# A change to a kernel

A Trainium2 kernel in Tile for eight cores. Each change is traced through the code before it is run; then its result is given, and at the end why.

## The inputs

From the reference program:

~~~python
kernel_name = 'mk_flamingo_gated_d1_seqx_r8_330a80'
~~~

The reference program's inputs, by name, type and shape, before any split over the cores:

~~~text
x: bfloat16 [8, 128, 128]
ctx_1024: bfloat16 [8, 128, 128]
g_xattn: bfloat16 [1]
g_ffn: bfloat16 [1]
L0_xattn_Wq: bfloat16 [128, 128]
L0_xattn_Wk: bfloat16 [128, 128]
L0_xattn_Wv: bfloat16 [128, 128]
L0_xattn_Wo: bfloat16 [128, 128]
L0_ffn_ln_gamma: bfloat16 [128]
L0_ffn_ln_beta: bfloat16 [128]
L0_ffn_router_w: bfloat16 [8, 128]
L0_ffn_gate_up_w: bfloat16 [8, 768, 128]
L0_ffn_down_w: bfloat16 [8, 128, 384]
L0_ffn_shared_gate_up_w: bfloat16 [256, 128]
L0_ffn_shared_down_w: bfloat16 [128, 128]
~~~

## The kernel

This version passes the check below.

~~~python
import concourse.bass as bass
import concourse.tile as tile
from concourse import mybir
from concourse.libnrt import (
    PhysicalAddress,
    get_dma_mask_from_physical,
    logical_to_physical_core_id,
)
F32 = mybir.dt.float32
F32R = mybir.dt.float32r
BF16 = mybir.dt.bfloat16
U32 = mybir.dt.uint32
ACT = mybir.ActivationFunctionType
ALU = mybir.AluOpType
AX = mybir.AxisListType
B = 8
S = 128
D = 128
E = 8
EPS = 1e-5
NEG = -1e9
SCALE = 8 ** -0.5
FOLD = float((1.0 + EPS) ** -0.5)
def input_shard_spec():
    return {
        "x": (("core_a", "core_b", "hbm"), None, None),
        "ctx_1024": (("core_a", "core_b", "hbm"), None, None),
    }
def kernel(tc: tile.TileContext, ins: dict, outs: list) -> None:
    nc = tc.nc
    out = outs[0]
    s, g, sp = nc.scalar, nc.gpsimd, nc.sync
    with tc.sbuf_pool(name="cst", bufs=1) as cst, tc.psum_pool(name="ps", bufs=1) as ps:
        def bank(tag, shape, dt, name):
            return ps.tile(shape, dt, name=name, tag=tag)
        def sb(shape, dt, name):
            return cst.tile(shape, dt, name=name)
        GROUPS = ((1, 2, 3, 4), (5, 6, 7))
        recv = [sb([32 * len(rs), 512], BF16, f"recv{i}") for i, rs in enumerate(GROUPS)]
        mine = sb([128, 128], BF16, "mine")
        with tc.manual_schedule():
            _compute(tc, ins, nc, bank, sb, mine)
        arrived = [tc.alloc_semaphore(f"arrived{i}") for i in range(2)]
        gathered = [tc.alloc_semaphore(f"gathered{i}") for i in range(2)]
        sent = tc.alloc_semaphore("sent")
        with tc.tile_critical(done={(gathered[0], 1): [recv[0]], (gathered[1], 1): [recv[1], mine]}):
            for arm in g.switch_core_id(n=128):
                rank = arm.logical % 8
                root = PhysicalAddress.from_phys(
                    logical_to_physical_core_id(arm.logical - rank, arm.node_id_4), arm.pa.node_id)
                total = [0, 0]
                for i, rs in enumerate(GROUPS):
                    for k, r in enumerate(rs):
                        src = PhysicalAddress.from_phys(
                            logical_to_physical_core_id(arm.logical - rank + r, arm.node_id_4), arm.pa.node_id)
                        m = get_dma_mask_from_physical(src.phys, root.phys)
                        total[i] += 4 * m.bit_count()
                        if r == rank:
                            for a in range(4):
                                g.remote_dma(
                                    recv[i][32 * k:32 * k + 32, 128 * a:128 * a + 128], mine[32 * a:32 * a + 32, :],
                                    remote_sem=arrived[i], local_sem=sent,
                                    pid=root.pnc, routing_id=root.rid, dma_engine_mask=m)
                            for t, sem in zip(recv, gathered):
                                g.memset(t[:].bitcast(F32), 0.0).then_inc(sem, 1)
                            g.wait_ge(sent, 4 * m.bit_count())
                if rank == 0:
                    for i in range(2):
                        g.wait_ge(arrived[i], total[i])
                        g.nop().then_inc(gathered[i], 1)
        s.dma_start(out=out[0].rearrange("(p a) d -> a p d", a=4), in_=mine[:])
        for i, rs in enumerate(GROUPS):
            sp.dma_start(out=out[rs[0]:rs[-1] + 1].rearrange("r (p a) d -> (r p) (a d)", a=4), in_=recv[i][:])
def _compute(tc, ins, nc, bank, sb, mine):
    v, s, g, pe, sp = nc.vector, nc.scalar, nc.gpsimd, nc.tensor, nc.sync
    x_sb = sb([128, 128], BF16, "x_sb")
    ctx_sb = sb([128, 128], BF16, "ctx_sb")
    wq = sb([128, 128], BF16, "wq")
    wk_ = sb([128, 128], BF16, "wk_")
    wv = sb([128, 128], BF16, "wv")
    wo = sb([128, 128], BF16, "wo")
    rw = sb([8, 128], BF16, "rw")
    vecs = sb([128, 4], BF16, "vecs")
    gb = sb([128, 128], BF16, "gb")
    brow = sb([1, 128], BF16, "brow")
    sp.dma_start(out=x_sb[:], in_=ins["x"][0])
    s.dma_start(out=ctx_sb[:], in_=ins["ctx_1024"][0])
    s.preload_act_table_set("natural_log_exp_and_others")
    s.dma_start(out=rw[:], in_=ins["L0_ffn_router_w"][:, :])
    sp.dma_start(out=wk_[:], in_=ins["L0_xattn_Wk"][:, :])
    sp.dma_start(out=wv[:], in_=ins["L0_xattn_Wv"][:, :])
    with nc.allow_non_contiguous_dma(reason="per-partition vectors"):
        sp.dma_start(out=vecs[:, 0:1], in_=ins["L0_ffn_ln_gamma"][:].unsqueeze(1))
    dif = sb([128, 128], F32, "dif")
    g.iota(dif[:], pattern=[[1, 128]], base=0, channel_multiplier=-1, allow_small_or_imprecise_dtypes=True)
    g.dma_start(out=wq[:], in_=ins["L0_xattn_Wq"][:, :])
    with nc.allow_non_contiguous_dma(reason="per-partition vectors"):
        g.dma_start(out=vecs[:, 2:3], in_=ins["g_xattn"][:].partition_broadcast(128))
        g.dma_start(out=vecs[:, 3:4], in_=ins["g_ffn"][:].partition_broadcast(128))
        g.dma_start(out=wo[:], in_=ins["L0_xattn_Wo"][:, :])
        g.dma_start(out=vecs[:, 1:2], in_=ins["L0_ffn_ln_beta"][:].unsqueeze(1))
        g.dma_start(out=gb[:], in_=ins["L0_ffn_ln_gamma"][:].partition_broadcast(128))
        g.dma_start(out=brow[:], in_=ins["L0_ffn_ln_beta"][:].unsqueeze(0))
    guT = sb([128, 1, 6144], BF16, "guT")
    sguT = sb([128, 1, 256], BF16, "sguT")
    dnT = sb([128, 3, 1024], BF16, "dnT")
    sdnT = sb([128, 1, 128], BF16, "sdnT")
    gu = ins["L0_ffn_gate_up_w"][:, :, :].rearrange("e f d -> (e f) d")
    dn = ins["L0_ffn_down_w"][:, :, :].rearrange("e d f -> (e d) f")
    for kind, i in (("h", 0), ("g", 0), ("d", 0), ("g", 1), ("g", 2), ("g", 3), ("s", 0), ("d", 1)):
        if kind == "g":
            sp.dma_start_transpose(out=guT[:, :, 1536 * i:1536 * i + 1536], in_=gu[1536 * i:1536 * i + 1536, :])
        elif kind == "d":
            sp.dma_start_transpose(out=dnT[:, :, 512 * i:512 * i + 512], in_=dn[512 * i:512 * i + 512, :])
        elif kind == "h":
            sp.dma_start_transpose(out=sguT[:], in_=ins["L0_ffn_shared_gate_up_w"][:, :])
        else:
            sp.dma_start_transpose(out=sdnT[:], in_=ins["L0_ffn_shared_down_w"][:, :])
    epst = sb([128, 1], F32, "epst")
    ident = sb([128, 128], BF16, "ident")
    neg_ident = sb([128, 128], BF16, "neg_ident")
    perm = sb([128, 128], BF16, "perm")
    mask_qk = sb([128, 128], BF16, "mask_qk")
    mask_kq = sb([128, 128], BF16, "mask_kq")
    sel = sb([128, 4], F32, "sel")
    vf = sb([128, 4, 4, 8], F32, "vf")
    vxp = sb([128, 2, 4, 160], BF16, "vxp")
    ones_e = sb([128, 4, 32], BF16, "ones_e")
    ones_r = sb([1, 128], BF16, "ones_r")
    oner = sb([1, 128], F32, "oner")
    epsr = sb([1, 1], F32, "epsr")
    identr = sb([128, 128], F32R, "identr")
    gbf = sb([128, 128], F32, "gbf")
    xw = sb([128, 144], F32R, "xw")
    v.memset(epst[:], EPS)
    v.memset(ones_r[:], 1.0)
    v.memset(oner[:], 1.0)
    v.memset(epsr[:], (128.0 * EPS * EPS / (1.0 + EPS)) ** 0.5)
    dif_p = dif[:].rearrange("k (p a) -> k a p", a=4)
    v.tensor_scalar(
        out=perm[:].rearrange("k (a p) -> k a p", a=4), in0=dif_p, scalar1=0.0, scalar2=None, op0=ALU.is_equal)
    v.tensor_scalar(out=mask_qk[:], in0=dif[:], scalar1=0.0, scalar2=NEG, op0=ALU.is_gt, op1=ALU.mult)
    v.tensor_scalar(out=ident[:], in0=dif[:], scalar1=0.0, scalar2=None, op0=ALU.is_equal)
    v.tensor_scalar(
        out=mask_kq[:].rearrange("k (a p) -> k a p", a=4), in0=dif_p, scalar1=0.0, scalar2=NEG,
        op0=ALU.is_lt, op1=ALU.mult)
    v.tensor_scalar(out=neg_ident[:], in0=ident[:], scalar1=-1.0, scalar2=None, op0=ALU.mult)
    v.tensor_scalar(out=xw[:, 0:128], in0=ident[:], scalar1=-1.0 / 128, scalar2=None, op0=ALU.add)
    v.tensor_reduce(
        out=sel[:].unsqueeze(2), in_=ident[:].rearrange("p (g j c) -> p j g c", g=4, j=4),
        axis=AX.XY, op=ALU.max)
    v.memset(ones_e[:], 0.0)
    for b in range(4):
        v.memset(ones_e[:, b, 8 * b:8 * b + 8], 1.0)
    v.memset(vxp[:, :, :, 0:128], 0.0)
    io = sb([128, 8], F32, "io")
    g.iota(io[:], pattern=[[1, 8]], base=0, channel_multiplier=0, allow_small_or_imprecise_dtypes=True)
    g.tensor_copy(out=identr[:], in_=ident[:])
    g.remote_dma_hostgen_rebase()
    sps = []
    for gi in range(4):
        t = bank(f"A{gi}", [128, 4, 128], F32, f"sps{gi}")
        pe.matmul(t[:], lhsT=perm[:], rhs=mask_qk[:].unsqueeze(1).to_broadcast([128, 4, 128]), start=True, stop=False)
        sps.append(t)
    stp = {}
    ST_BANK = {0: "B0", 1: "B2", 2: "B3", 3: "B1"}
    def st_bank(gi):
        stp[gi] = bank(ST_BANK[gi], [128, 4, 128], F32, f"stp{gi}")
    def st_mask(gi, j0=0, j1=4):
        pe.matmul(
            stp[gi][:, j0:j1, :], lhsT=ident[:],
            rhs=mask_kq[:].unsqueeze(1).to_broadcast([128, j1 - j0, 128]), start=j0 == 0, stop=False)
    def keep_warm(t, n):
        for _ in range(n):
            pe.matmul(t[:, 0, :], lhsT=ident[:], rhs=mask_qk[:], start=True, stop=True)
    pcw = bank("B0", [128, 2, 128], BF16, "pcw")
    pwq = bank("B1", [128, 128], BF16, "pwq")
    pxn = bank("B2", [128, 128], F32, "pxn")
    pk = bank("B3", [128, 4, 128], F32, "pk")
    st = sb([128, 6], F32, "st")
    mv = sb([128, 2], F32, "mv")
    rstd = sb([128, 1], F32, "rstd")
    xn = sb([128, 128], BF16, "xn")
    cT = sb([128, 2, 128], BF16, "cT")
    wqT = sb([128, 128], BF16, "wqT")
    wvT = sb([128, 128], BF16, "wvT")
    wo_p = sb([128, 128], F32R, "wo_p")
    ow = sb([128, 392], F32R, "ow")
    vecf = sb([128, 2], F32, "vecf")
    rwT = sb([128, 8], F32R, "rwT")
    rwTg = sb([128, 8], F32R, "rwTg")
    betb = sb([128, 128], F32R, "betb")
    xnT = sb([128, 128], BF16, "xnT")
    kx = sb([128, 4, 128], BF16, "kx")
    qT = sb([128, 128], BF16, "qT")
    tg = sb([128, 2], F32, "tg")
    v.bn_stats(out=st[:], in_=x_sb[:])
    v.bn_aggr(out=mv[:], in_=st[:])
    s.activation(out=rstd[:], in_=mv[:, 1:2], func=ACT.Ln, bias=epst[:])
    s.activation(out=rstd[:], in_=rstd[:], func=ACT.Exp, scale=-0.5)
    v.tensor_scalar(out=xn[:], in0=x_sb[:], scalar1=mv[:, 0:1], scalar2=rstd[:], op0=ALU.subtract, op1=ALU.mult)
    pe.transpose(pcw[:, 0, :], ctx_sb[:], ident[:])
    keep_warm(pk, 1)
    pe.transpose(pcw[:, 1, :], wk_[:], ident[:])
    s.copy(out=cT[:], in_=pcw[:])
    keep_warm(pk, 1)
    pe.transpose(pwq[:], wq[:], ident[:])
    s.copy(out=wqT[:], in_=pwq[:])
    keep_warm(pk, 2)
    prw = bank("B0", [128, 8], F32, "prw")
    pe.matmul(prw[:], lhsT=rw[:], rhs=ident[0:8, 0:8], start=True, stop=True)
    s.copy(out=rwT[:], in_=prw[:])
    pe.matmul(pxn[:], lhsT=xn[:], rhs=perm[:], start=True, stop=True)
    pe.matmul(pk[:, 0, :], lhsT=cT[:, 1, :], rhs=cT[:, 0, :], start=True, stop=True)
    s.copy(out=xnT[:], in_=pxn[:])
    v.tensor_tensor(
        out=kx[:],
        in0=pk[:, 0, :].unsqueeze(1).to_broadcast([128, 4, 128]),
        in1=sel[:].unsqueeze(2).to_broadcast([128, 4, 128]),
        op=ALU.mult,
    )
    pwv = bank("B1", [128, 128], BF16, "pwv")
    pe.transpose(pwv[:], wv[:], ident[:])
    s.copy(out=wvT[:], in_=pwv[:])
    st_bank(0)
    st_mask(0, 0, 3)
    pq = bank("B2", [128, 128], F32, "pq")
    pe.matmul(pq[:], lhsT=wqT[:], rhs=xnT[:], start=True, stop=True)
    st_mask(0, 3, 4)
    st_bank(3)
    st_mask(3, 0, 3)
    s.activation(out=tg[:], in_=vecs[:, 2:4], func=ACT.Exp, scale=2.0)
    s.copy(out=qT[:], in_=pq[:])
    v.tensor_scalar(out=tg[:], in0=tg[:], scalar1=1.0, scalar2=None, op0=ALU.add)
    v.reciprocal(out=tg[:], in_=tg[:])
    v.tensor_scalar(out=tg[:], in0=tg[:], scalar1=-2.0, scalar2=1.0, op0=ALU.mult, op1=ALU.add)
    v.tensor_scalar(
        out=wo_p[:].rearrange("p (j g c) -> p j g c", g=4, j=4),
        in0=wo[:].rearrange("p (g j c) -> p j g c", g=4, j=4), scalar1=tg[:, 0:1], scalar2=None, op0=ALU.mult)
    pv_ = bank("B3", [128, 128], F32, "pv_")
    pe.matmul(pv_[:], lhsT=cT[:, 0, :], rhs=wvT[:], start=True, stop=True)
    s.copy(out=vf[:], in_=pv_[:].rearrange("p (g j c) -> p j g c", g=4, j=4))
    vhi = vxp[:, 0].rearrange("p j (g c) -> p j g c", c=40)[:, :, :, 0:8]
    vlo = vxp[:, 1].rearrange("p j (g c) -> p j g c", c=40)[:, :, :, 0:8]
    g.tensor_copy(out=vecf[:], in_=vecs[:, 0:2])
    g.tensor_scalar(out=vecf[:, 0:1], in0=vecf[:, 0:1], scalar1=FOLD, scalar2=None, op0=ALU.mult)
    g.tensor_tensor(out=rwTg[:], in0=rwT[:], in1=vecf[:, 0:1].to_broadcast([128, 8]), op=ALU.mult)
    g.tensor_copy(out=betb[:], in_=vecf[:, 1:2].to_broadcast([128, 128]))
    g.tensor_copy(out=vhi, in_=vf[:])
    g.tensor_tensor(out=vlo, in0=vf[:], in1=vhi, op=ALU.subtract)
    mrow = sb([128, 16], BF16, "mrow")
    pT = sb([128, 16, 128], BF16, "pT")
    for gi in range(4):
        r = slice(32 * gi, 32 * gi + 32)
        pe.matmul(sps[gi][:], lhsT=qT[r, :], rhs=kx[r], start=False, stop=True, tile_position=(32 * gi, 0))
    st_mask(3, 3, 4)
    st_bank(1)
    st_mask(1)
    st_bank(2)
    st_mask(2)
    for j in range(4):
        for gi in range(4):
            r = slice(32 * gi, 32 * gi + 32)
            pe.matmul(
                stp[gi][:, j, :], lhsT=kx[r, j, :], rhs=qT[r, :], start=False, stop=False,
                tile_position=(32 * gi, 0))
    HALVES = {gi: [(0, 4)] for gi in range(4)}
    for gi in range(4):
        for j0, j1 in HALVES[gi]:
            v.tensor_reduce(
                out=mrow[:, 4 * gi + j0:4 * gi + j1], in_=sps[gi][:, j0:j1, :], axis=AX.X, op=ALU.max)
    def sub_max_pe(gi, j0=0, j1=4):
        for j in range(j0, j1):
            h = 4 * gi + j
            pe.matmul(
                stp[gi][:, j, :], lhsT=mrow[:, h:h + 1].to_broadcast([128, 128]), rhs=neg_ident[:],
                start=False, stop=j == 3)
    def sub_max_act(gi, j0=0, j1=4):
        s.activation(
            out=pT[:, 4 * gi + j0:4 * gi + j1, :], in_=stp[gi][:, j0:j1, :], func=ACT.Exp, scale=SCALE)
    def sub_max(gi):
        for half in HALVES[gi]:
            sub_max_pe(gi, *half)
            sub_max_act(gi, *half)
    den = bank("A1", [128, 128], F32, "den")
    num = bank("A2", [128, 128], F32, "num")
    acc = bank("A3", [128, 128], F32, "acc")
    def pv(gi):
        for part in range(3):
            for j in range(4):
                r = slice(32 * j, 32 * j + 32)
                p = pT[:, 4 * gi + j, :]
                if part == 0:
                    pe.matmul(
                        den[r, :], lhsT=ones_e[:, gi, :], rhs=p, start=gi == 0, stop=gi == 3,
                        tile_position=(0, 32 * j))
                else:
                    pe.matmul(
                        num[r, :], lhsT=vxp[:, part - 1, j, 32 * gi:32 * gi + 32], rhs=p,
                        start=gi == 0 and part == 1, stop=gi == 3 and part == 2, tile_position=(0, 32 * j))
    htg = sb([128, 2], F32, "htg")
    sub_max_pe(0)
    pwc = bank("A0", [128, 16], F32, "pwc")
    pe.matmul(pwc[:, 0:8], lhsT=xw[:, 0:128], rhs=rwTg[:], start=True, stop=True)
    pe.matmul(pwc[:, 8:16], lhsT=betb[:], rhs=rwT[:], start=True, stop=True)
    sub_max_act(0)
    s.copy(out=xw[:, 128:144], in_=pwc[:])
    g.tensor_scalar(out=htg[:], in0=tg[:, 1:2].to_broadcast([128, 2]), scalar1=0.5, scalar2=None, op0=ALU.mult)
    g.tensor_scalar(out=gbf[:], in0=gb[:], scalar1=FOLD, scalar2=None, op0=ALU.mult)
    sub_max(1)
    sub_max(2)
    pwo = bank("A0", [128, 392], F32, "pwo")
    pe.matmul(pwo[:, 0:136], lhsT=wo_p[:], rhs=xw[:, 0:136], start=True, stop=True)
    pe.matmul(pwo[:, 136:264], lhsT=x_sb[:], rhs=perm[:], start=True, stop=True)
    pe.matmul(pwo[:, 264:392], lhsT=wo_p[:], rhs=identr[:], start=True, stop=True)
    sub_max(3)
    pv(0)
    pv(1)
    pv(2)
    s.copy(out=ow[:, 0:264], in_=pwo[:, 0:264])
    warm = bank("B0", [128, 4, 128], F32, "warm")
    pv(3)
    x1v = bank("B2", [128, 129], F32, "x1v")
    x1 = bank("B1", [128, 136], F32, "x1")
    pe.matmul(acc[:], lhsT=perm[:], rhs=x_sb[:], start=True, stop=False)
    pe.matmul(x1v[:, 128:129], lhsT=oner[:], rhs=epsr[:], start=True, stop=False)
    pe.matmul(x1v[:, 0:128], lhsT=ow[:, 136:264], rhs=xw[:, 0:128], start=False, stop=False)
    pe.matmul(x1[:], lhsT=ow[:, 136:264], rhs=xw[:, 0:136], start=True, stop=False)
    keep_warm(warm, 5)
    oT = sb([128, 128], F32R, "oT")
    oTb = sb([128, 128], BF16, "oTb")
    owb = sb([128, 128], BF16, "owb")
    g.tensor_copy(out=owb[:], in_=ow[:, 0:128])
    lden = sb([128, 128], F32, "lden")
    rden = sb([128, 128], F32, "rden")
    s.activation(out=lden[:], in_=den[:], func=ACT.Ln)
    s.activation(out=rden[:], in_=lden[:], func=ACT.Exp, scale=-1.0)
    v.tensor_tensor(out=oTb[:], in0=num[:], in1=rden[:], op=ALU.mult)
    v.tensor_tensor(out=oT[:], in0=num[:], in1=rden[:], op=ALU.mult)
    s.copy(out=ow[:, 264:392], in_=pwo[:, 264:392])
    sq = sb([128, 129], F32, "sq")
    var = sb([128, 1], F32, "var")
    rs = sb([128, 1], F32, "rs")
    xg = sb([128, 128], BF16, "xg")
    drs = sb([128, 128], BF16, "drs")
    lg = sb([128, 8], F32, "lg")
    mx = sb([128, 8], F32, "mx")
    nT = sb([128, 128], BF16, "nT")
    sdnS = sb([128, 128], BF16, "sdnS")
    pn = bank("A2", [128, 128], F32, "pn")
    pe.matmul(x1v[:, 0:128], lhsT=oTb[:], rhs=owb[:], start=False, stop=True)
    s.activation(out=sq[:], in_=x1v[:], func=ACT.Square, accum_out=var[:])
    pe.matmul(x1[:], lhsT=oT[:], rhs=ow[:, 0:136], start=False, stop=True)
    v.tensor_tensor(out=xg[:], in0=x1[:, 0:128], in1=gbf[:], op=ALU.mult)
    pe.matmul(acc[:], lhsT=oT[:], rhs=ow[:, 264:392], start=False, stop=False)
    pe.matmul(pn[:], lhsT=brow[:], rhs=ones_r[:], start=True, stop=False)
    s.activation(out=rs[:], in_=var[:], func=ACT.Ln, scale=1.0 / 128)
    s.activation(out=rs[:], in_=rs[:], func=ACT.Exp, scale=-0.5)
    s.preload_act_table_set("silu_and_others")
    keep_warm(warm, 8)
    v.tensor_scalar(out=drs[:], in0=ident[:], scalar1=rs[:], scalar2=None, op0=ALU.mult)
    pe.matmul(pn[:], lhsT=xg[:], rhs=drs[:], start=False, stop=True)
    v.scalar_tensor_tensor(
        out=lg[:], in0=x1[:, 128:136], scalar=rs[:], in1=xw[:, 136:144], op0=ALU.mult, op1=ALU.add)
    v.max(out=mx[:], in_=lg[:])
    v.tensor_copy(out=nT[:], in_=pn[:])
    order = [(e, b) for e in range(6) for b in range(3)] + [(6, b) for b in range(3)] + [(8, 0)] + [(7, b) for b in range(3)]
    steps, at = [], 0
    for n in (2, 4, 4, 4, 4, 4, 3):
        steps.append(order[at:at + n])
        at += n
    last = {e: max(i for i, st_ in enumerate(steps) for x in st_ if x[0] == e) for e in range(9)}
    ypa = bank("A1", [128, 4, 128], F32, "ypa")
    gps, ups, hs, sgs, ybf = {}, {}, {}, {}, {}
    dc = sb([128, 6, 128], BF16, "dc")
    comb = sb([128, 8], F32, "comb")
    comw = sb([128, 1], BF16, "comw")
    cbb = sb([128, 128], BF16, "cbb")
    nTw = sb([128, 128], BF16, "nTw")
    def proj(i, half):
        if i >= len(steps):
            return
        n = len(steps[i])
        tag = ("B2", "B1", "A0")[i % 3] if half == 0 else ("B3", "B0", "A2", "B3", "B0", "B1", "B3")[i]
        t = bank(tag, [128, n, 128], F32, f"gu{half}_{i}")
        for k, (e, b) in enumerate(steps[i]):
            if e == 8:
                w = sguT[:, 0, 128 * half:128 * half + 128]
            else:
                c0 = e * 768 + half * 384 + b * 128
                w = guT[:, 0, c0:c0 + 128]
            rhs = nTw[:] if half and e == 7 else nT[:]
            pe.matmul(t[:, k, :], lhsT=w, rhs=rhs, start=True, stop=True)
        (ups if half else gps)[i] = t
    def silu(i):
        if i >= len(steps):
            return
        sgs[i] = sb([128, len(steps[i]), 128], F32, f"sg{i}")
        s.activation(out=sgs[i][:], in_=gps[i][:], func=ACT.Silu)
    def hmul(i):
        hs[i] = sb([128, len(steps[i]), 128], BF16, f"h{i}")
        v.tensor_tensor(out=hs[i][:], in0=ups[i][:], in1=sgs[i][:], op=ALU.mult)
    yps = {0: ypa}
    SLOT = {0: (0, 0), 1: (0, 1), 2: (1, 0), 3: (1, 1), 4: (0, 2), 5: (2, 0), 6: (1, 2)}
    def yslot(e):
        b, k = SLOT[e]
        return yps[b][:, k, :]
    def down(i, stop=False):
        n = len(steps[i])
        for k, (e, b) in enumerate(steps[i]):
            if e >= 7:
                w = sdnS[:] if e == 8 else dnT[:, b, e * 128:e * 128 + 128]
                pe.matmul(acc[:], lhsT=hs[i][:, k, :], rhs=w, start=False, stop=stop and k == n - 1)
            else:
                pe.matmul(
                    yslot(e), lhsT=hs[i][:, k, :], rhs=dnT[:, b, e * 128:e * 128 + 128], start=b == 0, stop=b == 2)
    def yevac(e, n=2):
        b, k = SLOT[e]
        t = sb([128, n, 128], BF16, f"y{e}")
        s.copy(out=t[:], in_=yps[b][:, k:k + n, :])
        for i in range(n):
            ybf[e + i] = t[:, i, :]
    def accum(e):
        pe.matmul(acc[:], lhsT=dc[:, e, :], rhs=ybf[e], start=False, stop=False)
    proj(0, 0)
    proj(1, 0)
    proj(0, 1)
    proj(1, 1)
    ix = sb([128, 8], U32, "ix")
    nb = sb([128, 1], F32, "nb")
    th = sb([128, 8], F32, "th")
    dn_ = sb([128, 8], F32, "dn_")
    ex = sb([128, 8], F32, "ex")
    zs = sb([128, 1], F32, "zs")
    cc = sb([128, 1], F32, "cc")
    u = sb([128, 1], F32, "u")
    ixf = sb([128, 2], F32, "ixf")
    ca = sb([128, 8], F32, "ca")
    cb = sb([128, 8], F32, "cb")
    ms = sb([128, 8], F32, "ms")
    md = sb([128, 8], F32, "md")
    v.tensor_scalar(out=nb[:], in0=mx[:, 0:1], scalar1=-0.5, scalar2=None, op0=ALU.mult)
    v.max_index(out=ix[:], in_max=mx[:], in_values=lg[:])
    s.activation(out=th[:], in_=mx[:], func=ACT.Tanh, scale=0.5, bias=nb[:])
    silu(0)
    v.tensor_scalar(out=dn_[:], in0=th[:], scalar1=-1.0, scalar2=1.0, op0=ALU.mult, op1=ALU.add)
    v.reciprocal(out=dn_[:], in_=dn_[:])
    proj(2, 0)
    silu(1)
    g.tensor_copy(out=ixf[:], in_=ix[:, 0:2])
    g.tensor_scalar(out=ca[:], in0=io[:], scalar1=ixf[:, 0:1], scalar2=htg[:, 0:1], op0=ALU.is_equal, op1=ALU.mult)
    g.tensor_scalar(out=cb[:], in0=io[:], scalar1=ixf[:, 1:2], scalar2=htg[:, 0:1], op0=ALU.is_equal, op1=ALU.mult)
    g.tensor_tensor(out=ms[:], in0=ca[:], in1=cb[:], op=ALU.add)
    g.tensor_tensor(out=md[:], in0=ca[:], in1=cb[:], op=ALU.subtract)
    hmul(0)
    v.scalar_tensor_tensor(out=ex[:], in0=th[:], scalar=1.0, in1=dn_[:], op0=ALU.add, op1=ALU.mult, accum_out=zs[:])
    g.tensor_scalar(out=cc[:], in0=ex[:, 1:2], scalar1=-0.5, scalar2=0.5, op0=ALU.mult, op1=ALU.add)
    g.tensor_tensor(out=sdnS[:], in0=sdnT[:, 0, :], in1=tg[:, 1:2].to_broadcast([128, 128]), op=ALU.mult)
    v.reciprocal(out=zs[:], in_=zs[:])
    proj(3, 0)
    proj(2, 1)
    silu(2)
    hmul(1)
    s.activation(out=u[:], in_=cc[:], func=ACT.Tanh, scale=zs[:])
    v.scalar_tensor_tensor(out=comb[:], in0=md[:], scalar=u[:], in1=ms[:], op0=ALU.mult, op1=ALU.add)
    proj(3, 1)
    down(0)
    proj(4, 0)
    silu(3)
    hmul(2)
    g.tensor_copy(out=comw[:], in_=comb[:, 7:8])
    def diag(e):
        g.tensor_tensor(
            out=dc[:, e:e + 2, :], in0=ident[:].unsqueeze(1).to_broadcast([128, 2, 128]),
            in1=comb[:, e:e + 2].unsqueeze(2).to_broadcast([128, 2, 128]), op=ALU.mult)
    diag(0)
    proj(5, 0)
    proj(4, 1)
    pcb = bank("B2", [128, 128], F32, "pcb")
    pe.matmul(pcb[:], lhsT=comw[:].to_broadcast([128, 128]), rhs=ident[:], start=True, stop=True)
    down(1)
    silu(4)
    s.copy(out=cbb[:], in_=pcb[:])
    g.tensor_tensor(out=nTw[:], in0=nT[:], in1=cbb[:], op=ALU.mult)
    diag(2)
    diag(4)
    hmul(3)
    silu(5)
    yevac(0)
    yps[1] = bank("A2", [128, 4, 128], F32, "ypb")
    down(2)
    proj(5, 1)
    proj(6, 0)
    proj(6, 1)
    hmul(4)
    down(3)
    silu(6)
    hmul(5)
    yevac(2)
    yps[2] = bank("A0", [128, 1, 128], F32, "yp5")
    down(4)
    accum(0)
    accum(1)
    hmul(6)
    yevac(4, 1)
    yevac(5, 1)
    down(5)
    accum(2)
    accum(3)
    y6 = sb([128, 128], F32, "y6")
    v.tensor_scalar(out=y6[:], in0=yslot(6), scalar1=comb[:, 6:7], scalar2=None, op0=ALU.mult)
    accum(4)
    accum(5)
    down(6, stop=True)
    v.tensor_tensor(out=mine[:], in0=y6[:], in1=acc[:], op=ALU.add)
~~~

## The check

Each version is built for the chip and then run in the instruction-level simulator with its race detector on. The run must end, and the outputs must be finite and agree with the reference within bounds. A version can fail by a data race, a semaphore race, a deadlock, NaN or inf, wrong values, a read of memory that it has not written, or a refusal by the build. The simulator fills memory that was never written with NaN and refuses most reads of bytes that still belong to an earlier tile. Tile gives a tile its slot at its first write; tiles of one tag take their slots in the order in which the code first writes them, while other ready work may be reordered; a deadlock over slots is found when the kernel is built.

## Change 1, to the kernel above

~~~diff
--- before.py
+++ after.py
@@ -86,7 +86,6 @@
     sp.dma_start(out=x_sb[:], in_=ins["x"][0])
     s.dma_start(out=ctx_sb[:], in_=ins["ctx_1024"][0])
     s.preload_act_table_set("natural_log_exp_and_others")
-    s.dma_start(out=rw[:], in_=ins["L0_ffn_router_w"][:, :])
     sp.dma_start(out=wk_[:], in_=ins["L0_xattn_Wk"][:, :])
     sp.dma_start(out=wv[:], in_=ins["L0_xattn_Wv"][:, :])
     with nc.allow_non_contiguous_dma(reason="per-partition vectors"):
@@ -94,6 +93,7 @@
     dif = sb([128, 128], F32, "dif")
     g.iota(dif[:], pattern=[[1, 128]], base=0, channel_multiplier=-1, allow_small_or_imprecise_dtypes=True)
     g.dma_start(out=wq[:], in_=ins["L0_xattn_Wq"][:, :])
+    g.dma_start(out=rw[:], in_=ins["L0_ffn_router_w"][:, :])
     with nc.allow_non_contiguous_dma(reason="per-partition vectors"):
         g.dma_start(out=vecs[:, 2:3], in_=ins["g_xattn"][:].partition_broadcast(128))
         g.dma_start(out=vecs[:, 3:4], in_=ins["g_ffn"][:].partition_broadcast(128))
@@ -152,7 +152,6 @@
     v.memset(ones_e[:], 0.0)
     for b in range(4):
         v.memset(ones_e[:, b, 8 * b:8 * b + 8], 1.0)
-    v.memset(vxp[:, :, :, 0:128], 0.0)
     io = sb([128, 8], F32, "io")
     g.iota(io[:], pattern=[[1, 8]], base=0, channel_multiplier=0, allow_small_or_imprecise_dtypes=True)
     g.tensor_copy(out=identr[:], in_=ident[:])
@@ -173,9 +172,9 @@
     def keep_warm(t, n):
         for _ in range(n):
             pe.matmul(t[:, 0, :], lhsT=ident[:], rhs=mask_qk[:], start=True, stop=True)
-    pcw = bank("B0", [128, 2, 128], BF16, "pcw")
+    pc = bank("B0", [128, 128], BF16, "pc")
+    pw = bank("B2", [128, 128], BF16, "pw")
     pwq = bank("B1", [128, 128], BF16, "pwq")
-    pxn = bank("B2", [128, 128], F32, "pxn")
     pk = bank("B3", [128, 4, 128], F32, "pk")
     st = sb([128, 6], F32, "st")
     mv = sb([128, 2], F32, "mv")
@@ -198,21 +197,22 @@
     v.bn_aggr(out=mv[:], in_=st[:])
     s.activation(out=rstd[:], in_=mv[:, 1:2], func=ACT.Ln, bias=epst[:])
     s.activation(out=rstd[:], in_=rstd[:], func=ACT.Exp, scale=-0.5)
+    pe.transpose(pc[:], ctx_sb[:], ident[:])
+    v.tensor_copy(out=cT[:, 0, :], in_=pc[:])
     v.tensor_scalar(out=xn[:], in0=x_sb[:], scalar1=mv[:, 0:1], scalar2=rstd[:], op0=ALU.subtract, op1=ALU.mult)
-    pe.transpose(pcw[:, 0, :], ctx_sb[:], ident[:])
     keep_warm(pk, 1)
-    pe.transpose(pcw[:, 1, :], wk_[:], ident[:])
-    s.copy(out=cT[:], in_=pcw[:])
-    keep_warm(pk, 1)
+    pe.transpose(pw[:], wk_[:], ident[:])
+    s.copy(out=cT[:, 1, :], in_=pw[:])
     pe.transpose(pwq[:], wq[:], ident[:])
     s.copy(out=wqT[:], in_=pwq[:])
-    keep_warm(pk, 2)
-    prw = bank("B0", [128, 8], F32, "prw")
+    keep_warm(pk, 3)
+    pe.matmul(pk[:, 0, :], lhsT=cT[:, 1, :], rhs=cT[:, 0, :], start=True, stop=True)
+    pxn = bank("B0", [128, 128], F32, "pxn")
+    pe.matmul(pxn[:], lhsT=xn[:], rhs=perm[:], start=True, stop=True)
+    s.copy(out=xnT[:], in_=pxn[:])
+    prw = bank("B2", [128, 8], F32, "prw")
     pe.matmul(prw[:], lhsT=rw[:], rhs=ident[0:8, 0:8], start=True, stop=True)
     s.copy(out=rwT[:], in_=prw[:])
-    pe.matmul(pxn[:], lhsT=xn[:], rhs=perm[:], start=True, stop=True)
-    pe.matmul(pk[:, 0, :], lhsT=cT[:, 1, :], rhs=cT[:, 0, :], start=True, stop=True)
-    s.copy(out=xnT[:], in_=pxn[:])
     v.tensor_tensor(
         out=kx[:],
         in0=pk[:, 0, :].unsqueeze(1).to_broadcast([128, 4, 128]),
@@ -240,6 +240,9 @@
     pv_ = bank("B3", [128, 128], F32, "pv_")
     pe.matmul(pv_[:], lhsT=cT[:, 0, :], rhs=wvT[:], start=True, stop=True)
     s.copy(out=vf[:], in_=pv_[:].rearrange("p (g j c) -> p j g c", g=4, j=4))
+    s.activation(
+        out=vxp[:].rearrange("p a j c -> p (a j) c")[:, :, 0:128],
+        in_=ident[:].unsqueeze(1).to_broadcast([128, 8, 128]), func=ACT.Copy, scale=0.0)
     vhi = vxp[:, 0].rearrange("p j (g c) -> p j g c", c=40)[:, :, :, 0:8]
     vlo = vxp[:, 1].rearrange("p j (g c) -> p j g c", c=40)[:, :, :, 0:8]
     g.tensor_copy(out=vecf[:], in_=vecs[:, 0:2])
~~~

### Trace

1. Hunks in order.
   - Hunks 1 and 2: the load of `rw` ([8,128] BF16) moves from the `s` queue to `g`, behind the `wq` load.
   - Hunk 3: the DVE memset of `vxp[:, :, :, 0:128]` goes.
   - Hunk 4: `pcw` [128,2,128] in B0 becomes `pc` (B0) and `pw` (B2), and the early `pxn` in B2 goes.
   - Hunk 5: the transposes get two evacuations, DVE for `cT[:, 0, :]` and ACT for `cT[:, 1, :]`. `pk` is now computed before `pxn` (now B0) and `prw` (now B2), and the warm matmuls on `pk` are regrouped.
   - Hunk 6: a ScalarE Copy with `scale=0.0` writes columns 0:128 of the eight (a j) rows of `vxp`.

2. `rw` load. The old queue was `s`, and the Trainium skill says a casting DMA is possible only from GpSimd. A plain load is legal on either side, so the dtype cannot be a new problem. The reader is `pe.matmul(prw[:], lhsT=rw[:], rhs=ident[0:8, 0:8], ...)`, which is later in the text, so Tile places the DMA's full completion wait on it. On `g`, only `g.iota(dif...)` and the `wq` load stand in front, and neither waits on PE. Eight local loads now sit on `g` where seven did; the added one has eight short rows.

3. Who writes `vxp` before it is read? First writer: `s.activation(out=vxp[:].rearrange("p a j c -> p (a j) c")[:, :, 0:128], ...)`. The strides of a and j are 640 and 160, and 640 = 4*160, so they merge into one dimension of 8 with step 160. The output shape is [128, 8, 128]. The input `ident[:].unsqueeze(1).to_broadcast([128, 8, 128])` has the same shape, with a step of 0 in the middle, and dim 0 remains the partitions. The operands have three dims and 1024 elements per partition, all in SBUF as BF16.

4. What values? `ident` comes from `is_equal`, so it holds 0 or 1, and 0.0 times either is 0. It is written on DVE long before, so no NaN is multiplied by zero. Copy is one of the cheap functions that every table set carries, according to the Trainium skill, so the set loaded for Ln and Exp serves it.

5. Does the zeroing erase v? `vhi` and `vlo` cover columns 40*g to 40*g+7: 0..7, 40..47, 80..87, 120..127, all inside 0:128. The copies `g.tensor_copy(out=vhi, in_=vf[:])` and `g.tensor_tensor(out=vlo, ...)` are traced after the activation. The overlap is a write after write between ACT and Pool, for which Tile emits a wait. The zeros therefore land first. `vlo` also reads `vhi`, after it.

6. Reads of `vxp`: `lhsT=vxp[:, part - 1, j, 32 * gi:32 * gi + 32]`. For gi=0 that is 0..31, for gi=1 32..63, for gi=3 96..127. Columns 128..159 are not read, just as they were not written by the removed memset. No unwritten byte is reached.

7. PSUM order per tag, by first write.
   - B0: `pc`, `pxn`, `stp0`.
   - B1: `pwq`, `pwv`, `stp3`.
   - B2: `pw`, `prw`, `pq`, `stp1`.
   - B3: `pk`, `pv_`, `stp2`.
   Each handover needs the readers of the earlier tile: `pc` is read by `v.tensor_copy(out=cT[:, 0, :], in_=pc[:])`, `pxn` by the `xnT` copy, `pw` by the `cT[:, 1, :]` copy, `prw` by the `rwT` copy. All readers are traced before the next tile of the tag is first written, so no stale use of a name remains. `pcw` has no use left.

8. Can the queues form a cycle?
   - PE: `pc` transpose, one warm matmul, `pw` and `pwq` transposes, three warm matmuls, `pk`, `pxn`, `prw`, `pwv`, `stp0`, `pq`.
   - DVE: bn_stats, bn_aggr, `cT[:, 0, :]`, `xn`, `kx`.
   - ACT: Ln, Exp, `cT[:, 1, :]`, `wqT`, `xnT`, `rwT`, `wvT`.
   The DVE copy waits on the `pc` transpose, which waits on `ctx_sb` and `ident` only. `xn` waits on the ACT Exp, which waits on bn_aggr, ahead of the copy on DVE. `pk` waits on both halves of `cT`. `pxn` waits on `xn` and on the release of `pc`, both earlier on DVE. `prw` waits on the release of `pw`, early on ACT, and on the `rw` DMA. `pq` waits on `wqT`, `xnT` and `rwT`'s release of B2; all three ACT copies depend only on PE work before `pq`. Every edge points backwards, so the order is acyclic.

9. Does the regrouped warm-up damage `pk`? `keep_warm` writes `t[:, 0, :]` with `start=True`, four times in all, and then the real `pk[:, 0, :]` matmul overwrites with `start=True` as well. Per the Trainium skill, MATMULs start and complete in program order, so the real product is the last writer. The only reader, `kx`, is traced after it.

10. Bank collisions and operand rules. While DVE reads `pc` in B0, PE writes B3, then B2 and B1. While ACT reads B2, PE is on B1 or B3. PE comes back to B0 with `pxn` only after the wait on the DVE reader, and to B2 with `prw` only after the ACT reader. A BF16 read from PSUM by DVE is legal at its element size, and the transpose writes its input dtype at unit step with an even count. `pxn` and `prw` stay F32.

11. Removed waits. The memset's removal takes away a DVE to Pool dependency on `vxp`; the ACT to Pool one of step 5 replaces it. On ACT the new instruction sits between the `vf` copy and `sub_max_act(0)`. Its only input dependency is on `ident`, and nothing earlier has touched `vxp`, so it cannot stall on Pool or PE.

12. Weighing. No fault followed from any hunk: the arithmetic is the same, only banks, engines and order differ. The riskiest new access is the ACT zero-fill of `vxp` under the Pool writes; it is closed by `g.tensor_copy(out=vhi, in_=vf[:])` coming later in the text, with a tracked overlap. What remains uncertain is the builder's view of the merged and broadcast operands, which look legal. The forecast is a pass.

Verdict before the run: it passes the check (chance of passing: 90 in 100).

### Result

The version passed the check.

## Why change 1 passed

A near version read memory that it had not written, or went out of bounds:

~~~text
concourse.bass_interp.WorkerFailure: Worker process crashed during simulation: 1 (exit code 1), 2 (exit code 1), 3 (exit code 1), 4 (exit code 1), 5 (exit code 1), 6 (exit code 1), 7 (exit code 1), 8 (exit code 1)
Worker 1 raised RuntimeError: Attempt to read data for psum tensor pc_187 (id: 5) accessed memory that's uninitialized
(The other workers' errors are in this exception's `raised`, and on stderr.)
~~~

From that version to this one:

~~~diff
--- before.py
+++ after.py
@@ -198,7 +198,7 @@
     s.activation(out=rstd[:], in_=mv[:, 1:2], func=ACT.Ln, bias=epst[:])
     s.activation(out=rstd[:], in_=rstd[:], func=ACT.Exp, scale=-0.5)
+    pe.transpose(pc[:], ctx_sb[:], ident[:])
     v.tensor_copy(out=cT[:, 0, :], in_=pc[:])
     v.tensor_scalar(out=xn[:], in0=x_sb[:], scalar1=mv[:, 0:1], scalar2=rstd[:], op0=ALU.subtract, op1=ALU.mult)
-    pe.transpose(pc[:], ctx_sb[:], ident[:])
     keep_warm(pk, 1)
     pe.transpose(pw[:], wk_[:], ident[:])
~~~

The easiest place to break is the split of the old `pcw` evacuation. `cT[:, 0, :]` is now filled by `v.tensor_copy(out=cT[:, 0, :], in_=pc[:])` on DVE, and `pc` has exactly one writer. In this version `pe.transpose(pc[:], ctx_sb[:], ident[:])` stands on the line before that copy. Tile therefore sees a write followed by a read, and makes DVE wait for PE.

The near version had the same two lines with the transpose after the copy and after the `xn` scaling. Its run stopped with "Attempt to read data for psum tensor pc_187 (id: 5) accessed memory that's uninitialized". That names the tile; the copy is its only reader in the printed code. With the read traced first, no write precedes it to wait for, and the later transpose can only be ordered behind the read.

The deciding rule is in the code's trace order: dependencies follow the order in which accesses are written. The message confirms that the checker refuses such a read.

The rest holds too. `pxn` reuses B0 only after that copy, and `prw` reuses B2 only after the `cT[:, 1, :]` copy. `vxp` columns 0:128 are zeroed before `vhi` and `vlo` are written, and before `pv` reads them.

On a chip. No chip run of this version is shown, and a pass in the simulator leaves that open.

The trace in hindsight. Step 8 bears on the deciding place: it has the `pc` transpose feed the DVE copy, with the transpose waiting only on `ctx_sb` and `ident`. It took that direction without naming the fact that makes it true, namely that the transpose is written above the copy. Step 7 compared readers with the next tile of each tag and did not compare the first write of `pc` with its read. Step 12 placed the greatest risk at the `vxp` zero-fill, which was sound. The run settles the doubt left there, that the builder might refuse the merged and broadcast operands.

To carry over. When a PSUM evacuation is split and its halves are moved among other instructions, check for each new tile that its writer is written above its first reader, and not only that the next tile of the tag comes later.
